# A change to a kernel

A Trainium2 kernel in raw Bass. Each change is traced through the code before it is run; then its result is given, and at the end why.

## The inputs

From the reference program:

~~~python
kernel_name = 'mk_xattn_seq_d2_seqx_r4_e37ab4'
~~~

The reference program's inputs, by name, type and shape:

~~~text
x: float32 [32, 128, 512]
ctx_2048: float32 [32, 128, 512]
mask_Bx1xSxS2_ff0: float32 [32, 1, 128, 128]
L0_xattn_w_qk: float32 [128, 128]
L0_xattn_w_v: float32 [128, 128]
L0_xattn_b_v: float32 [128]
L0_xattn_w_t: float32 [128, 128]
L0_xattn_b_t: float32 [128]
L1_xattn_Wq: float32 [512, 512]
L1_xattn_bq: float32 [512]
L1_xattn_Wk: float32 [512, 128]
L1_xattn_bk: float32 [128]
L1_xattn_Wv: float32 [512, 128]
L1_xattn_bv: float32 [128]
L1_xattn_Wo: float32 [512, 512]
L1_xattn_bo: float32 [512]
L1_xattn_gamma: float32 [512]
L1_xattn_beta: float32 [512]
~~~

## The kernel

This version passes the check below. Parts that the changes do not touch are left out, as marked.

~~~python
from contextlib import ExitStack
import numpy as np
import concourse.bass as bass
from concourse import mybir
F32 = mybir.dt.float32
F32R = mybir.dt.float32r
I32 = mybir.dt.int32
ALU = mybir.AluOpType
ACT = mybir.ActivationFunctionType
AX = mybir.AxisListType
P = 128
B = 32
PAIRS = B // 2
N = 512
KC = N // P
KV = 8
G = 4
# ... lines 18 to 25 left out
BW = P + 2
MROWS = 2 * G * 2
C_ID = 0
# ... lines 29 to 56 stand in the diff
    now = [n for n, s in uses if s in stages]
    before = [n for n, s in uses if s in stages_before]
    assert len(now) % slots == 0 and len(before) % slots == 0
    plan = {}
# ... lines 61 to 68 left out
def build_xattn(nc, x, ctx, mask, w_qk, w_v, w_t, b_t, Wq, Wk, Wv, Wo, bo, gamma, beta, columns, consts, out):
    es = ExitStack()
    with es:
        def sb(name, shape, dt=F32):
            return es.enter_context(nc.sbuf_tensor(name, shape, dt))
        def ps(name, shape):
            return es.enter_context(nc.psum_tensor(name, shape, F32))
        cst = sb("cst", [P, C_ALL])
        ident = cst[:, C_ID:C_ID + P]
        kvmask = cst[:, C_KVMASK:C_KVMASK + KV]
        ones_eo = cst[:, C_ONES:C_ONES + 4 * HD].rearrange("p (o c) -> p o c", o=2)
# ... lines 80 to 89 stand in the diff
        gram_h = sb("gram_h", [P, P], F32R)
        gram_l = sb("gram_l", [P, P], F32R)
        cw_h = sb("cw_h", [P, CW], F32R)
# ... lines 93 to 95 left out
        setup = att[:].rearrange("p a b n -> p (a b n)")
        cw_s = setup[:, 4 * N:4 * N + CW]
        wqk_s, wv_s, wt_s, wtT_s = (setup[:, 5 * N + n * P:5 * N + (n + 1) * P] for n in range(4))
# ... lines 99 to 136 left out
        qstack = sb("qstack", [P, KV // 2, 2, G, P], F32R)
        kstack = sb("kstack", [P, 2, KV, P], F32R)
        vts = sb("vts", [P, 2, P])
        v2 = sb("v2", [P, 2, KV, 2 * HD])
        qh = sb("qh", [P, 2, G, P], F32R)
        ql = sb("ql", [P, 2, G, P], F32R)
        maxima = sb("maxima", [P, 2, G * KV])
        mrow = sb("mrow", [P, 2, KV // 2, 2, 2 * G], F32R)
        mrep = sb("mrep", [2 * G * KV, G, P], F32R)
        prob = sb("prob", [P, KV, G * P])
# ... lines 147 to 161 left out
        SEMS = dict(
            xh_done=2, x_split=2, yh_done=2, y_split=2, kb_done=2, kp_done=1, ta_done=4, tv_done=2, xrb_done=2, gam_done=2, out_ready=2, ln_var=6, ln_step=13,
            z_ps=2, tva_ps=8, et_ps=2, k_ps=1, v_ps=1, vt_ps=2, en_ps=8, b_ps=4,
            q_ps=4, r_ps=2, mx_ps=16, m_ps=2, st_ps=16, den_ps=2, o_ps=2, wo_ps=2,
# ... lines 166 to 168 left out
            x2_done=2, x2l_done=2, etl_done=2, kl_done=1, ql_done=4, max_done=16, mrow_done=4, mrep_done=2, dinv_done=2,
            at_done=2, atl_done=2, res_done=2, bns_done=2, ln_sums=1, ln_guess=1,
        )
        sem = {k: es.enter_context(nc.semaphore(k)) for k in SEMS}
        x_in = es.enter_context(nc.semaphore("x_in"))
# ... lines 174 to 179 stand in the diff
        wqk_in = es.enter_context(nc.semaphore("wqk_in"))
        w0_in = es.enter_context(nc.semaphore("layer0_weights_in"))
        wkv_in = es.enter_context(nc.semaphore("wkv_in"))
        wq_in = es.enter_context(nc.semaphore("wq_in"))
        wo_in = es.enter_context(nc.semaphore("wo_in"))
        rows_in = es.enter_context(nc.semaphore("rows_in"))
        allmask_in = es.enter_context(nc.semaphore("allmask_in"))
        setup_pe = es.enter_context(nc.semaphore("setup_pe"))
        setup_dve = es.enter_context(nc.semaphore("setup_dve"))
        cw_ready = es.enter_context(nc.semaphore("cw_ready"))
        wkv_high = es.enter_context(nc.semaphore("wkv_high"))
        wkv_ready = es.enter_context(nc.semaphore("wkv_ready"))
        wq_high = es.enter_context(nc.semaphore("wq_high"))
        wq_ready = es.enter_context(nc.semaphore("wq_ready"))
        wo_high = es.enter_context(nc.semaphore("wo_high"))
        wo_ready = es.enter_context(nc.semaphore("wo_ready"))
        mask_sums_done = es.enter_context(nc.semaphore("mask_sums_done"))
        flag_marks = es.enter_context(nc.semaphore("flag_marks"))
        flag_ps = es.enter_context(nc.semaphore("flag_ps"))
        last_rows = es.enter_context(nc.semaphore("last_rows"))
        flag_ready = es.enter_context(nc.semaphore("flag_ready"))
        zeros_ready = es.enter_context(nc.semaphore("zeros_ready"))
        def wait(eng, name, pair, n):
            value = pair * SEMS[name] + (n + 1)
            if isinstance(value, int) and value <= 0:
                return
            eng.wait_ge(sem[name], value)
        RELEASE = {}
        for j in range(2):
# ... lines 209 to 212 left out
            RELEASE[f"m{j}"] = ("mrep_done", j, 2)
# ... lines 214 to 241 left out
        block = es.enter_context(nc.Block())
        @block.sync
        def _(sp):
            def load_x(pair):
                sp.dma_start(xs[:], x[bass.ts(pair, 2)].rearrange("b c n -> c b n")).then_inc(x_in, 16)
            def load_y(pair):
                sp.dma_start(ys[:], ctx[bass.ts(pair, 2)].rearrange("b c n -> c b n")).then_inc(y_in, 16)
            def load_mask(pair):
                sp.dma_start(mk[:], mask[bass.ts(pair, 2)].rearrange("b o l s -> l (b o) s")).then_inc(mask_in, 16)
            def store(pair, j):
                sp.dma_start(out[bass.ds(pair * 2 + j, 1)].rearrange("b l h -> l b h"),
                             outb[:, j:j + 1, :]).then_inc(out_sem[j], 16)
            def stack_q(q):
                wait(sp, "ql_done", q, G - 1)
                wait(sp, "st_ps", q - 1, 15)
                for p in range(KV // 2):
# ... lines 258 to 268 stand in the diff
                wait(sp, "st_ps", i - 1, 15)
                for p in range(KV // 2):
                    rows, heads = slice(32 * p, 32 * p + 32), slice(2 * p, 2 * p + 2)
                    for part, src in enumerate((kbh[rows, :, heads], kbh[rows, :, heads], kpl[rows])):
                        sp.dma_start(kstack[32 * part:32 * part + 32, :, heads].bitcast(F32),
                                     src.bitcast(F32)).then_inc(kstack_in, 16)
            def iteration(i, load_next, s1, s2, s3, setup=False):
                if load_next:
                    wait(sp, "x_split", i, 1)
                    load_x(i + 1)
                if setup:
                    sp.dma_start(stage_w, Wq.rearrange("(k p) n -> p k n", p=P)).then_inc(wq_in, 16)
                    for dst, src in ((bo_b, bo), (gamma_b, gamma), (beta_b, beta)):
                        sp.dma_start(dst[:], src.partition_broadcast(P)).then_inc(rows_in, 16)
                    sp.wait_ge(mask_sums_done, 1)
# ... lines 284 to 290 stand in the diff
                            sp.wait_ge(last_rows, 3)
                        else:
                            wait(sp, "out_ready", i - 2, j)
                        store(i - 2, j)
                if s1:
                    if not isinstance(i, int) or i > 0:
# ... lines 297 to 306 stand in the diff
            load_x(0)
            sp.dma_start(cst[:], consts).then_inc(cst_in, 16)
            for dst, src in ((wt_s, w_t), (wv_s, w_v), (cols[:], columns),
                             (cb_s[:, A0:A0 + P], b_t.partition_broadcast(P))):
                sp.dma_start(dst, src).then_inc(w0_in, 16)
            load_y(0)
            sp.dma_start(stage_kv[:, 0], Wk.rearrange("(k p) n -> p k n", p=P)).then_inc(wkv_in, 16)
            sp.dma_start(stage_kv[:, 1], Wv.rearrange("(k p) n -> p k n", p=P)).then_inc(wkv_in, 16)
            sp.dma_start(all_masks, mask.rearrange("b o l s -> (b o l s)").rearrange("(p f) -> p f", p=P)
                         ).then_inc(allmask_in, 16)
            iteration(0, True, True, False, False, setup=True)
            iteration(1, True, True, True, False)
            iteration(2, True, True, True, True)
            with sp.Fori(3, PAIRS - 1) as i:
# ... lines 321 to 324 left out
            for j in range(2):
                sp.wait_ge(out_sem[j], 16 * PAIRS)
        @block.gpsimd
        def _(pool):
            one_col = ones_eo[:, 0, 0:1].broadcast_to([P, N])
# ... lines 330 to 338 left out
            def split_y(i, j):
# ... lines 340 to 342 left out
                nc.gpsimd.tensor_tensor(yh[:, j], ys[:, j], one_col, ALU.mult).then_inc(sem["yh_done"], 1)
                wait(pool, "yh_done", i, j)
                nc.gpsimd.tensor_tensor(yl[:, j], ys[:, j], yh[:, j].bitcast(F32), ALU.subtract
# ... lines 346 to 352 stand in the diff
                                            kvmask.unsqueeze(2).broadcast_to(shape), ALU.mult
                                            ).then_inc(sem["kb_done"], 1)
                shape = [P, 2, 2, P]
                nc.gpsimd.tensor_tensor(kpl[:], kl[:].bitcast(F32).unsqueeze(2).broadcast_to(shape),
                                        parity.unsqueeze(1).unsqueeze(3).broadcast_to(shape), ALU.mult
                                        ).then_inc(sem["kp_done"], 1)
            def add_bias(i, j, h):
                wait(pool, "ta_raw", i, 4 * j + 2 * h + 1)
                part = ta[:, j, 2 * h:2 * h + 2]
                nc.gpsimd.tensor_tensor(part, part, cb_s[:].unsqueeze(1).broadcast_to([P, 2, CW]), ALU.add
                                        ).then_inc(sem["ta_done"], 1)
            def scale_values(i, j):
# ... lines 365 to 367 left out
                nc.gpsimd.tensor_tensor(part, part, rowinv[:, j].unsqueeze(2).broadcast_to([P, KC, BW]), ALU.mult
# ... lines 369 to 456 left out
        def _(pe):
            mm = nc.tensor.matmul
# ... lines 459 to 465 left out
            mm(outt[:, 0:P], b0_s.broadcast_to([P, P]), wtT_s, start=True, stop=True).then_inc(setup_pe, 1)
            pe.wait_ge(setup_dve, 3)
            def z_project(i, plan, j):
# ... lines 469 to 473 left out
                mm(o, gram_l[:], xh[:, j], start=False, stop=True).then_inc(sem["z_ps"], 1)
            def tva_project(i, plan, j, k):
# ... lines 476 to 481 left out
                mm(o[:, 0:X0], a, cw_l[:, 0:X0], start=False, stop=True).then_inc(sem["tva_ps"], 1)
            def energy(i, plan, j, n):
                name = f"en{j}{n}"
                if n == 0:
                    wait(pe, "zl_done", i, j)
                    wait(pe, "y_split", i, j)
                wait_slot(pe, plan, name, i)
                o = wide[:, slot(plan, name)]
                a, b = yh[:, j, bass.ts(n, P)], yl[:, j, bass.ts(n, P)]
                mm(o, a, zh[:, j], start=True, stop=False)
                mm(o, a, zl[:, j], start=False, stop=False)
                mm(o, b, zh[:, j], start=False, stop=True).then_inc(sem["en_ps"], 1)
            def attend(i, plan, j, h):
                name = f"b{j}{h}"
                if h == 0:
                    wait(pe, "tv_done", i, j)
                wait_slot(pe, plan, name, i)
                for half in range(2):
                    m = 2 * h + half
                    o = wide[:, slot(plan, name), half * 256:half * 256 + BW]
                    for n in range(KC):
                        last = mm(o, att[:, j, n, bass.ts(m, P)], ta[:, j, n, 0:BW], start=n == 0, stop=n == KC - 1)
                last.then_inc(sem["b_ps"], 1)
            def ctx_transpose(i, plan, j):
                name = f"et{j}"
                if j == 0:
                    pe.wait_ge(y_in, i * 16 + 16)
                wait_slot(pe, plan, name, i)
                for k in range(KC):
                    last = nc.tensor.transpose(gen[:, slot(plan, name), bass.ts(k, P)], ys[:, j, bass.ts(k, P)], ident)
                last.then_inc(sem["et_ps"], 1)
            def kv_project(i, plan, name, n, done):
                wait(pe, "etl_done", i, 1)
                wait_slot(pe, plan, name, i)
                o = gen[:, slot(plan, name), 0:2 * P]
                for k in range(KC):
                    mm(o, wkv_h[:, n, k], eth[:, k], start=k == 0, stop=False)
                    mm(o, wkv_h[:, n, k], etl[:, k], start=False, stop=False)
                    last = mm(o, wkv_l[:, n, k], eth[:, k], start=False, stop=k == KC - 1)
                last.then_inc(sem[done], 1)
# ... lines 522 to 526 left out
            def q_project(q, plan, i, g):
# ... lines 528 to 532 left out
                for k in range(KC):
                    mm(o, wq_h[:, k, g], x2h[:, k], start=k == 0, stop=False)
                    mm(o, wq_h[:, k, g], x2l[:, k], start=False, stop=False)
                    last = mm(o, wq_l[:, k, g], x2h[:, k], start=False, stop=k == KC - 1)
                last.then_inc(sem["q_ps"], 1)
            def residual_transpose(q, plan, i, j):
                name = f"r{j}"
                wait(pe, "x2_done", q, j)
                wait_slot(pe, plan, name, i)
                for k in range(KC):
                    last = nc.tensor.transpose(gen[:, slot(plan, name), bass.ts(k, P)], x2[:, k, j], ident)
                last.then_inc(sem["r_ps"], 1)
            def max_scores(q, plan, i, j, g, half, masked):
                name = f"mx{j}{g}{half}"
                if half == 0:
                    wait(pe, "ql_done", q, g)
                if g == 0 and half == 0:
                    wait(pe, "kb_done", q, j)
                wait_slot(pe, plan, name, i)
                o = wide[:, slot(plan, name)]
                last = mm(o, qh[:, j, g], kbh[:, j, 4 * half:4 * half + 4], start=True, stop=not masked)
                if masked:
                    last = mm(o, ident, mk[:, j].unsqueeze(1).broadcast_to([P, 4, P]), start=False, stop=True)
                last.then_inc(sem["mx_ps"], 1)
            def max_spread(q, plan, i, j):
                name = f"m{j}"
                wait(pe, "mrow_done", q, 2 * j + 1)
                wait_slot(pe, plan, name, i)
# ... lines 561 to 579 stand in the diff
            def weigh(q, j, dst, operand, done):
                wait(pe, "prob_done", q, 8 * j + 7)
                wait(pe, "at_done", q, j - 1)
                for odd in range(2):
                    for p in range(KV // 2):
                        last = mm(dst[32 * p:32 * p + 32, :], operand(2 * p + odd, odd), prob[:, 2 * p + odd],
                                  start=odd == 0, stop=odd == 1, tile_position=(0, 32 * p))
                last.then_inc(sem[done], 1)
            def denominators(q, j):
                weigh(q, j, den, lambda kv, odd: ones_eo[:, odd], "den_ps")
            def values(q, j):
                if j == 0:
                    wait(pe, "v2_done", q, 3)
                weigh(q, j, outt, lambda kv, odd: v2[:, j, kv], "o_ps")
            def out_project(q, plan, i, j):
                name = f"wo{j}"
                if isinstance(i, int) and i == 1 and j == 0:
# ... lines 597 to 600 left out
                for g in range(G):
                    mm(o, ath[:, g], wo_h[:, g], start=g == 0, stop=False)
                    mm(o, ath[:, g], wo_l[:, g], start=False, stop=False)
                    last = mm(o, atl[:, g], wo_h[:, g], start=False, stop=g == G - 1)
                last.then_inc(sem["wo_ps"], 1)
            def iteration(i, plan, s0, s1, s2, masked):
                q = i - 1
                def both_max_scores(j, g):
                    max_scores(q, plan, i, j, g, 0, masked)
                    max_scores(q, plan, i, j, g, 1, masked)
# ... lines 611 to 613 left out
                for n in range(3):
                    if s2:
                        q_project(q, plan, i, n)
                    if s1:
                        energy(i, plan, 0, n)
                    if s2 and n > 0:
                        both_max_scores(0, n - 1)
                if s2:
                    q_project(q, plan, i, 3)
                for g in range(2, G):
                    if s1:
                        tva_project(i, plan, 1, 2 * g - 4)
                        tva_project(i, plan, 1, 2 * g - 3)
                    if s2:
                        both_max_scores(0, g)
                if s1:
# ... lines 630 to 685 stand in the diff
            pe.wait_ge(cw_ready, 1)
            iteration(0, FIRST, True, True, False, False)
            pe.wait_ge(flag_marks, 1)
            mm(den[0:1, 0:1], flag_col[:, 0:1], ones_eo[:, 0, 0:1], start=True, stop=False)
            mm(den[0:1, 0:1], flag_col[:, 1:2], ones_eo[:, 0, 0:1], start=False, stop=True).then_inc(flag_ps, 1)
# ... lines 691 to 693 left out
            def rest(masked):
                if masked:
                    pe.wait_ge(mask_in, 16)
                iteration(1, SECOND, True, True, True, masked)
                with pe.Fori(2, PAIRS - 1) as i:
                    if masked:
                        pe.wait_ge(mask_in, i * 16)
                    iteration(i, FULL, True, True, True, masked)
                if masked:
                    pe.wait_ge(mask_in, (PAIRS - 1) * 16)
                iteration(PAIRS - 1, NEXT_TO_LAST, False, True, True, masked)
                if masked:
                    pe.wait_ge(mask_in, PAIRS * 16)
                iteration(PAIRS, LAST, False, False, True, masked)
# ... lines 708 to 712 left out
        def _(act):
# ... lines 714 to 718 left out
            def exp_energy(i, plan, j, n):
                wait(act, "negmax_done", i, 4 * j + n)
                wait(act, "b_ps", i - 1, 2 * j + 1)
                nc.scalar.activation(att[:, j, n], wide[:, slot(plan, f"en{j}{n}")], exp_f,
                                     bias=negmax[:, j, n:n + 1], accum_out=rowsum[:, j, n:n + 1]
                                     ).then_inc(sem["exp_done"], 1)
# ... lines 725 to 730 left out
            def ctx_high(i, plan, j):
                wait(act, "et_ps", i, j)
                wait(act, "q_ps", i - 1, 3)
                nc.scalar.activation(eth[:, :, j], gen[:, slot(plan, f"et{j}")].rearrange("p (k s) -> p k s", k=KC),
                                     copy_f).then_inc(sem["eth_done"], 1)
            def k_high(i, plan):
                wait(act, "k_ps", i, 0)
                wait(act, "kb_done", i - 1, 1)
                nc.scalar.activation(kh[:], gen[:, slot(plan, "k"), 0:2 * P].rearrange("p (j s) -> p j s", j=2),
                                     ident_f, bias=bk_s).then_inc(sem["kh_done"], 1)
            def v_biased(i, plan):
                wait(act, "v_ps", i, 0)
                wait(act, "vt_ps", i - 1, 1)
                nc.scalar.activation(vts[:], gen[:, slot(plan, "v"), 0:2 * P].rearrange("p (j s) -> p j s", j=2),
                                     ident_f, bias=bv_s).then_inc(sem["vts_done"], 1)
# ... lines 746 to 753 left out
            def x2_high(i, j):
                wait(act, "x2_done", i, j)
                wait(act, "v_ps", i, 0)
                nc.scalar.activation(x2h[:, :, j], x2[:, :, j], copy_f).then_inc(sem["x2h_done"], 1)
            def q_high(q, plan, g):
                wait(act, "q_ps", q, g)
                wait(act, "st_ps", q - 1, 15)
                nc.scalar.activation(qh[:, :, g], gen[:, slot(plan, f"q{g}"), 0:2 * P].rearrange("p (j l) -> p j l", j=2),
                                     ident_f, bias=bq_s[:, g:g + 1]).then_inc(sem["qh_done"], 1)
            def residual(q, plan, j):
                wait(act, "r_ps", q, j)
                wait(act, "nrm_done", q - 1, j)
                nc.scalar.activation(res[:, j], gen[:, slot(plan, f"r{j}")], copy_f).then_inc(sem["xr_done"], 1)
            def exp_scores(q, plan, j, kv):
                wait(act, "st_ps", q, 8 * j + kv)
                if kv == 0:
                    wait(act, "o_ps", q, j - 1)
                    if isinstance(q, int) and q == 0 and j == 0:
                        act.wait_ge(wo_ready, 1)
                nc.scalar.activation(prob[:, kv], wide[:, slot(plan, f"st{j}{kv}")], exp_f
                                     ).then_inc(sem["prob_done"], 1)
            def at_high(q, j):
                wait(act, "at_done", q, j)
                wait(act, "wo_ps", q, j - 1)
                nc.scalar.activation(ath[:], at[:].rearrange("p (g l) -> p g l", g=G), copy_f
                                     ).then_inc(sem["ath_done"], 1)
            def normalise(q, j):
                wait(act, "ln_step", q, 12)
                store_before = q * 16
                if not isinstance(store_before, int) or store_before > 0:
# ... lines 784 to 786 left out
            def sum_masks(half):
                act.wait_ge(allmask_in, 16)
                part = all_masks[:, half * B * P // 2:(half + 1) * B * P // 2]
                nc.scalar.activation(part, part, ACT.Abs, accum_out=mask_sums[:, half:half + 1]
                                     ).then_inc(mask_sums_done, 1)
            def iteration(i, plan, s0, s1, s2, s3, setup=False):
                q = i - 1
                if s2:
                    x2_high(q, 1)
# ... lines 796 to 798 left out
                for n in range(3):
                    if s2:
                        q_high(q, plan, n)
                    if s1:
                        exp_energy(i, plan, 0, n)
# ... lines 804 to 808 left out
                if s3:
                    normalise(i - 2, 0)
                    if s1 or s2:
# ... lines 812 to 853 stand in the diff
                if s1:
                    v_place(i, plan, 0)
                    v_place(i, plan, 1)
                if setup:
# ... lines 858 to 860 left out
                    sum_masks(1)
                    act.wait_ge(wo_in, 16)
# ... lines 863 to 870 stand in the diff
            iteration(0, FIRST, True, True, False, False, setup=True)
            iteration(1, SECOND, True, True, True, False)
# ... lines 873 to 879 left out
        def _(dve):
            tt, stt, cp = nc.vector.tensor_tensor, nc.vector.scalar_tensor_tensor, nc.vector.tensor_copy
# ... lines 882 to 886 left out
            cp(gram_h[:], gen[:, 0, 0:P]).then_inc(setup_dve, 1)
            cp(wtT_s, den[:, 0:P]).then_inc(setup_dve, 1)
# ... lines 889 to 891 left out
            cp(cw_s[:, X0:CW], ident)
            cp(cw_s[:, A0:X0], den[:, 0:P])
            dve.wait_ge(setup_pe, 2)
            cp(cb_s[:, 0:P], outt[:, 0:P])
            cp(cw_s[:, 0:P], wide[:, 0, 0:P]).then_inc(setup_dve, 1)
            dve.wait_ge(setup_dve, 4)
            cp(cw_h[:], cw_s).then_inc(setup_dve, 1)
# ... lines 899 to 908 stand in the diff
                tt(wkv_l[:], stage_kv, wkv_h[:].bitcast(F32), ALU.subtract).then_inc(wkv_ready, 1)
            def setup_query_weights():
# ... lines 911 to 927 left out
            def energy_max(i, plan, j, n):
                wait(dve, "en_ps", i, 4 * j + n)
                wait(dve, "exp_done", i - 1, 4 * j + n)
                nc.vector.tensor_reduce(negmax[:, j, n:n + 1], wide[:, slot(plan, f"en{j}{n}")],
                                        AX.X, ALU.max, negate=True).then_inc(sem["negmax_done"], 1)
            def row_inverse(i, j):
                wait(dve, "exp_done", i, 4 * j + 3)
                wait(dve, "tv_done", i - 1, j)
                nc.vector.reciprocal(rowinv[:, j], rowsum[:, j]).then_inc(sem["rowinv_done"], 1)
            def layer0_out(i, plan, j):
# ... lines 938 to 954 left out
            def x2_low(i, j):
                wait(dve, "x2h_done", i, j)
                wait(dve, "v_ps", i, 0)
                tt(x2l[:, :, j], x2[:, :, j], x2h[:, :, j].bitcast(F32), ALU.subtract).then_inc(sem["x2l_done"], 1)
            def ctx_low(i, plan, j):
                wait(dve, "eth_done", i, j)
                wait(dve, "q_ps", i - 1, 3)
                tt(etl[:, :, j], gen[:, slot(plan, f"et{j}")].rearrange("p (k s) -> p k s", k=KC),
                   eth[:, :, j].bitcast(F32), ALU.subtract).then_inc(sem["etl_done"], 1)
            def k_low(i, plan):
                wait(dve, "kh_done", i, 0)
                wait(dve, "kp_done", i - 1, 0)
                stt(kl[:], gen[:, slot(plan, "k"), 0:2 * P].rearrange("p (j s) -> p j s", j=2), bk_s,
                    kh[:].bitcast(F32), ALU.add, ALU.subtract).then_inc(sem["kl_done"], 1)
            def q_low(q, plan, g):
                wait(dve, "qh_done", q, g)
                wait(dve, "st_ps", q - 1, 15)
                stt(ql[:, :, g], gen[:, slot(plan, f"q{g}"), 0:2 * P].rearrange("p (j l) -> p j l", j=2),
                    bq_s[:, g:g + 1], qh[:, :, g].bitcast(F32), ALU.add, ALU.subtract).then_inc(sem["ql_done"], 1)
            def score_max(q, plan, j, g, half):
                wait(dve, "mx_ps", q, 8 * j + 2 * g + half)
                if g == 0 and half == 0:
                    wait(dve, "mrow_done", q - 1, 2 * j + 1)
                at_head = g * KV + 4 * half
                nc.vector.tensor_reduce(maxima[:, j, at_head:at_head + 4],
                                        wide[:, slot(plan, f"mx{j}{g}{half}")].rearrange("p (b s) -> p b s", s=P),
                                        AX.X, ALU.max, negate=True).then_inc(sem["max_done"], 1)
            def max_split(q, j):
# ... lines 983 to 986 left out
                cp(high, heads).then_inc(sem["mrow_done"], 1)
                wait(dve, "mrow_done", q, 2 * j)
# ... lines 989 to 995 stand in the diff
                wait(dve, "den_ps", q, j)
                wait(dve, "atl_done", q + j - 1, 1 - j)
# ... lines 998 to 1007 left out
            def residual_add(q, plan, j):
                wait(dve, "wo_ps", q, j)
                wait(dve, "xrb_done", q, j)
                tt(res[:, j], gen[:, slot(plan, f"wo{j}")], res[:, j], ALU.add).then_inc(sem["res_done"], 1)
            def row_statistics(q, j):
                wait(dve, "res_done", q, j)
                wait(dve, "ln_var", q - 1, 5)
                nc.vector.bn_stats(bns[:, j], res[:, j]).then_inc(sem["bns_done"], 1)
# ... lines 1016 to 1019 left out
            def finish_last_rows():
# ... lines 1021 to 1025 left out
                dve.wait_ge(last_rows, 1)
                tt(outb[:, 1], outb[:, 1], gamma_b[:], ALU.mult).then_inc(last_rows, 1)
                dve.wait_ge(last_rows, 2)
# ... lines 1029 to 1037 stand in the diff
                    residual_add(i - 2, FULL, 1)
                    row_statistics(i - 2, 1)
                for n in range(3):
                    if s2:
                        q_low(q, plan, n)
                    if s1:
                        energy_max(i, plan, 0, n)
# ... lines 1045 to 1092 stand in the diff
                if s2:
# ... lines 1094 to 1106 stand in the diff
            setup_flag_value()
            iteration(1, SECOND, True, True, True, False)
            iteration(2, FULL, True, True, True, True)
# ... lines 1110 to 1115 left out
def shape_constants():
    c = np.zeros((P, C_ALL), np.float32)
    c[:, C_ID:C_ID + P] = np.eye(P)
    for k in range(KV):
        c[HD * k:HD * (k + 1), C_KVMASK + k] = 1.0
        c[HD * k:HD * (k + 1), C_ODD + k % 2] = 1.0
# ... lines 1122 to 1125 left out
    for pair in range(KV // 2):
        for part in range(2):
            for g in range(G):
# ... lines 1129 to 1135 stand in the diff
def kernel(x, ctx_2048, mask_Bx1xSxS2_ff0, L0_xattn_w_qk, L0_xattn_w_v, L0_xattn_b_v, L0_xattn_w_t, L0_xattn_b_t,
           L1_xattn_Wq, L1_xattn_bq, L1_xattn_Wk, L1_xattn_bk, L1_xattn_Wv, L1_xattn_bv, L1_xattn_Wo, L1_xattn_bo,
           L1_xattn_gamma, L1_xattn_beta):
    import concourse.bacc as bacc
    from concourse.bass_utils import run_bass_kernel_spmd
    wq = np.asarray(L1_xattn_Wq).reshape(N, KV, G, HD).transpose(0, 2, 1, 3).reshape(N, N)
    wo = np.asarray(L1_xattn_Wo).reshape(KV, G, HD, N).transpose(1, 0, 2, 3).reshape(N, N)
    bq = np.asarray(L1_xattn_bq).reshape(KV, G, HD).transpose(0, 2, 1).reshape(P, G)
# ... lines 1144 to 1157 left out
~~~

## The check

Each version is built for the chip and then run in the instruction-level simulator with its race detector on. The run must end, and the outputs must be finite and agree with the reference within bounds. A version can fail by a data race, a semaphore race, a deadlock, NaN or inf, wrong values, a read of memory that it has not written, or a refusal by the build. The simulator fills memory that was never written with NaN and refuses most reads of bytes that still belong to an earlier tile.

## Change 1, to the kernel above

~~~diff
--- before.py
+++ after.py
@@ -29,28 +29,28 @@
 C_KVMASK = C_ID + P
 C_ONES = C_KVMASK + KV
 C_GMASK = C_ONES + 2 * 2 * HD
-C_SEL = C_GMASK + G
-C_ODD = C_SEL + KV
+C_ODD = C_GMASK + G
 C_MODD = C_ODD + 2
 C_LN = C_MODD + 2
 LN_CONSTANTS = (1.0 / N, LN_EPS, 0.25, -0.5, 1.5)
 C_ALL = C_LN + len(LN_CONSTANTS)
 GEN_USES = (
     [(f"q{g}", 2) for g in range(G)]
-    + [("m0", 2), ("r0", 2), ("r1", 2), ("m1", 2)]
-    + [("et0", 1), ("et1", 1), ("wo0", 2), ("k", 1), ("v", 1), ("z0", 0), ("z1", 0)]
-    + [("vt0", 1), ("vt1", 1), ("wo1", 2)]
+    + [("m0", 2), ("et0", 1), ("et1", 1), ("r0", 2), ("r1", 2)]
+    + [("k", 1), ("v", 1), ("m1", 2)]
+    + [("z0", 0), ("z1", 0), ("wo0", 2), ("vt0", 1), ("vt1", 1), ("wo1", 2)]
 )
 WIDE_USES = (
     [(f"tva0{k}", 1) for k in range(KC)]
     + [("en00", 1), ("en01", 1), ("mx000", 2), ("mx001", 2), ("en02", 1), ("mx010", 2), ("mx011", 2)]
     + [("tva10", 1), ("tva11", 1), ("mx020", 2), ("mx021", 2), ("tva12", 1), ("tva13", 1)]
-    + [("mx030", 2), ("mx031", 2), ("en03", 1), ("en10", 1), ("mx100", 2), ("mx101", 2)]
-    + [u for kv in range(6) for u in ((f"st0{kv}", 2), (f"mx1{(kv + 2) // 2}{kv % 2}", 2))]
-    + [("st06", 2), ("st07", 2)]
-    + [("en11", 1)] + [(f"st1{kv}", 2) for kv in range(4)]
-    + [("en12", 1), ("en13", 1)] + [(f"st1{kv}", 2) for kv in range(4, KV)]
-    + [(f"b{j}{h}", 1) for j in range(2) for h in range(2)]
+    + [("mx030", 2), ("mx031", 2), ("en03", 1), ("en10", 1)]
+    + [("mx100", 2), ("mx101", 2), ("mx110", 2), ("mx111", 2)]
+    + [("st00", 2), ("st01", 2), ("en11", 1), ("mx120", 2), ("mx121", 2)]
+    + [("st02", 2), ("st03", 2), ("en12", 1), ("mx130", 2), ("mx131", 2)]
+    + [("st04", 2), ("st05", 2), ("en13", 1), ("st06", 2), ("st07", 2)]
+    + [(f"st1{kv}", 2) for kv in range(4)] + [("b00", 1), ("b01", 1)]
+    + [(f"st1{kv}", 2) for kv in range(4, KV)] + [("b10", 1), ("b11", 1)]
 )
 GEN_SLOTS, WIDE_SLOTS = 2, 4
 def ring(uses, slots, stages, stages_before):
@@ -80,10 +80,8 @@
         gmask = cst[0:64, C_GMASK:C_GMASK + G]
         parity = cst[:, C_ODD:C_ODD + 2]
         row_parity = cst[96:96 + MROWS, C_MODD:C_MODD + 2]
-        sel_f = cst[0:64, C_SEL:C_SEL + KV]
         per_n, ln_eps, quarter, minus_half, three_halves = (
             cst[:, c:c + 1].broadcast_to([P, 2]) for c in range(C_LN, C_ALL))
-        sel = sb("sel", [2 * G * KV, KV], F32R)
         ident_r = sb("ident_r", [P, P], F32R)
         cols = sb("cols", [P, G + 3])
         bq_raw, bk_s, bv_s, b0_s = cols[:, 0:G], cols[:, G:G + 1], cols[:, G + 1:G + 2], cols[:, G + 2:G + 3]
@@ -174,6 +172,7 @@
         y_in = es.enter_context(nc.semaphore("y_in"))
         mask_in = es.enter_context(nc.semaphore("mask_in"))
         qstack_in = [es.enter_context(nc.semaphore(f"qstack_in{p}")) for p in range(KV // 2)]
+        maxrow_in = [[es.enter_context(nc.semaphore(f"maxrow_in{j}{p}")) for p in range(KV // 2)] for j in range(2)]
         kstack_in = es.enter_context(nc.semaphore("kstack_in"))
         out_sem = [es.enter_context(nc.semaphore(f"out_done{j}")) for j in range(2)]
         cst_in = es.enter_context(nc.semaphore("constants_in"))
@@ -258,11 +257,11 @@
                     for part, src in enumerate((qh, ql, qh)):
                         sp.dma_start(qstack[32 * part:32 * part + 32, p].bitcast(F32),
                                      src[32 * p:32 * p + 32].bitcast(F32)).then_inc(qstack_in[p], 16)
-            def stack_maxima(q):
-                wait(sp, "mrep_done", q, 1)
+            def stack_maxima(q, j):
+                wait(sp, "mrep_done", q, j)
                 for p in range(KV // 2):
-                    sp.dma_start(qstack[96:96 + MROWS, p, 1].bitcast(F32),
-                                 mrep[MROWS * p:MROWS * (p + 1)].bitcast(F32)).then_inc(qstack_in[p], 16)
+                    sp.dma_start(qstack[96:96 + MROWS, p, j].bitcast(F32),
+                                 mrep[MROWS * p:MROWS * (p + 1)].bitcast(F32)).then_inc(maxrow_in[j][p], 16)
             def stack_k(i):
                 wait(sp, "kb_done", i, 1)
                 wait(sp, "kp_done", i, 0)
@@ -284,7 +283,13 @@
                     sp.dma_start(stage_o, Wo.rearrange("(g p) n -> p g n", g=G)).then_inc(wo_in, 16)
                 if s2:
                     stack_q(i - 1)
-                    stack_maxima(i - 1)
+                    stack_maxima(i - 1, 0)
+                if load_next:
+                    wait(sp, "y_split", i, 1)
+                    wait(sp, "et_ps", i, 1)
+                    load_y(i + 1)
+                if s2:
+                    stack_maxima(i - 1, 1)
                 if s3:
                     for j in range(2):
                         if j == 1 and isinstance(i, int) and i == PAIRS + 1:
@@ -297,10 +302,6 @@
                         sp.wait_ge(mask_in, i * 16)
                     wait(sp, "st_ps", i - 1, 15)
                     load_mask(i)
-                if load_next:
-                    wait(sp, "y_split", i, 1)
-                    wait(sp, "et_ps", i, 1)
-                    load_y(i + 1)
                 if s1:
                     stack_k(i)
             sp.dma_start(wqk_s, w_qk).then_inc(wqk_in, 16)
@@ -346,7 +347,8 @@
                                         ).then_inc(sem["y_split"], 1)
             def spread_k(i):
                 wait(pool, "kl_done", i, 0)
-                wait(pool, "st_ps", i - 1, 15)
+                wait(pool, "mx_ps", i - 1, 15)
+                wait(pool, "st_ps", i - 1, 0)
                 for j in range(2):
                     shape = [P, KV, P]
                     nc.gpsimd.tensor_tensor(kbh[:, j], kh[:, j].bitcast(F32).unsqueeze(1).broadcast_to(shape),
@@ -561,19 +563,16 @@
                 mm(gen[0:64, slot(plan, name)], mrow[:, j].rearrange("p a t m -> p (a t m)"), ident_r[:].unsqueeze(1).broadcast_to([P, G, P]), start=True, stop=True).then_inc(sem["m_ps"], 1)
             def scores(q, plan, i, j, kv, masked):
                 name = f"st{j}{kv}"
-                if kv == 0:
-                    wait(pe, "mrep_done", q, j)
                 if j == 0 and kv == 0:
                     pe.wait_ge(kstack_in, (q + 1) * 16 * 3 * (KV // 2))
                 if kv % 2 == 0:
-                    pe.wait_ge(qstack_in[kv // 2], q * 16 * 4 + 16 * (3 + j))
+                    if j == 0:
+                        pe.wait_ge(qstack_in[kv // 2], (q + 1) * 16 * 3)
+                    pe.wait_ge(maxrow_in[j][kv // 2], (q + 1) * 16)
                 wait_slot(pe, plan, name, i)
                 o = wide[:, slot(plan, name)]
-                rows = 96 + j * MROWS
-                last = mm(o, kstack[0:rows, j, kv], qstack[0:rows, kv // 2, j], start=True, stop=j == 1 and not masked)
-                if j == 0:
-                    last = mm(o, sel[:, kv:kv + 1].broadcast_to([2 * G * KV, P]), mrep[:], start=False,
-                              stop=not masked)
+                rows = 96 + MROWS
+                last = mm(o, kstack[0:rows, j, kv], qstack[0:rows, kv // 2, j], start=True, stop=not masked)
                 if masked:
                     last = mm(o, mk[:, j], ident.unsqueeze(1).broadcast_to([P, G, P]), start=False, stop=True)
                 last.then_inc(sem["st_ps"], 1)
@@ -630,56 +629,65 @@
                     energy(i, plan, 0, 3)
                     energy(i, plan, 1, 0)
                 if s2:
+                    both_max_scores(1, 0)
                     max_spread(q, plan, i, 0)
+                if s1:
+                    ctx_transpose(i, plan, 0)
+                    ctx_transpose(i, plan, 1)
+                if s2:
+                    both_max_scores(1, 1)
                     residual_transpose(q, plan, i, 0)
-                    both_max_scores(1, 0)
-                    for kv in range(6):
-                        scores(q, plan, i, 0, kv, masked)
-                        if kv == 0:
-                            residual_transpose(q, plan, i, 1)
-                        max_scores(q, plan, i, 1, (kv + 2) // 2, kv % 2, masked)
+                    residual_transpose(q, plan, i, 1)
+                    scores(q, plan, i, 0, 0, masked)
+                    scores(q, plan, i, 0, 1, masked)
+                if s1:
+                    energy(i, plan, 1, 1)
+                if s2:
+                    both_max_scores(1, 2)
+                if s1:
+                    if isinstance(i, int) and i == 0:
+                        pe.wait_ge(wkv_ready, 1)
+                    kv_project(i, plan, "k", 0, "k_ps")
+                if s2:
+                    scores(q, plan, i, 0, 2, masked)
+                    scores(q, plan, i, 0, 3, masked)
+                if s1:
+                    energy(i, plan, 1, 2)
+                if s2:
+                    both_max_scores(1, 3)
+                if s1:
+                    kv_project(i, plan, "v", 1, "v_ps")
+                if s2:
+                    scores(q, plan, i, 0, 4, masked)
+                    scores(q, plan, i, 0, 5, masked)
+                if s1:
+                    energy(i, plan, 1, 3)
+                if s2:
+                    max_spread(q, plan, i, 1)
                     scores(q, plan, i, 0, 6, masked)
                     scores(q, plan, i, 0, 7, masked)
-                if s1:
-                    energy(i, plan, 1, 1)
-                if s2:
-                    max_spread(q, plan, i, 1)
                     denominators(q, 0)
                     values(q, 0)
                     for kv in range(4):
                         scores(q, plan, i, 1, kv, masked)
                 if s1:
-                    ctx_transpose(i, plan, 0)
-                    ctx_transpose(i, plan, 1)
-                    energy(i, plan, 1, 2)
-                    energy(i, plan, 1, 3)
-                if s2:
-                    scores(q, plan, i, 1, 4, masked)
-                    scores(q, plan, i, 1, 5, masked)
-                    if s1:
-                        out_project(q, plan, i, 0)
-                    scores(q, plan, i, 1, 6, masked)
-                    scores(q, plan, i, 1, 7, masked)
-                if s1:
-                    if isinstance(i, int) and i == 0:
-                        pe.wait_ge(wkv_ready, 1)
-                    kv_project(i, plan, "k", 0, "k_ps")
-                    kv_project(i, plan, "v", 1, "v_ps")
-                if s2:
-                    denominators(q, 1)
+                    attend(i, plan, 0, 0)
+                    attend(i, plan, 0, 1)
+                if s2:
+                    for kv in range(4, KV):
+                        scores(q, plan, i, 1, kv, masked)
                 if s0:
                     z_project(i, plan, 0)
                     z_project(i, plan, 1)
                 if s2:
+                    out_project(q, plan, i, 0)
+                    denominators(q, 1)
                     values(q, 1)
-                    if not s1:
-                        out_project(q, plan, i, 0)
                 if s1:
                     v_transpose(i, plan, 0)
                     v_transpose(i, plan, 1)
-                    for j in range(2):
-                        attend(i, plan, j, 0)
-                        attend(i, plan, j, 1)
+                    attend(i, plan, 1, 0)
+                    attend(i, plan, 1, 1)
                 if s2:
                     out_project(q, plan, i, 1)
             iteration(-1, START, True, False, False, False)
@@ -812,42 +820,41 @@
                         normalise(i - 2, 1)
                 if s1:
                     exp_energy(i, plan, 0, 3)
+                    exp_energy(i, plan, 1, 0)
+                    ctx_high(i, plan, 0)
+                    ctx_high(i, plan, 1)
                 if s2:
                     residual(q, plan, 0)
-                if s1:
-                    exp_energy(i, plan, 1, 0)
-                if s2:
+                    residual(q, plan, 1)
                     exp_scores(q, plan, 0, 0)
-                    residual(q, plan, 1)
-                    for kv in range(1, KV):
-                        exp_scores(q, plan, 0, kv)
+                    exp_scores(q, plan, 0, 1)
                 if s1:
                     exp_energy(i, plan, 1, 1)
-                if s2:
+                if setup:
+                    sum_masks(0)
+                if s1:
+                    k_high(i, plan)
+                if s2:
+                    exp_scores(q, plan, 0, 2)
+                    exp_scores(q, plan, 0, 3)
+                if s1:
+                    exp_energy(i, plan, 1, 2)
+                    v_biased(i, plan)
+                if s2:
+                    exp_scores(q, plan, 0, 4)
+                    exp_scores(q, plan, 0, 5)
+                if s1:
+                    exp_energy(i, plan, 1, 3)
+                if s2:
+                    exp_scores(q, plan, 0, 6)
+                    exp_scores(q, plan, 0, 7)
                     for kv in range(4):
                         exp_scores(q, plan, 1, kv)
-                if s1:
-                    ctx_high(i, plan, 0)
-                if s2 and s1:
                     at_high(q, 0)
-                if s1:
-                    ctx_high(i, plan, 1)
-                if s2:
-                    exp_scores(q, plan, 1, 4)
-                    exp_scores(q, plan, 1, 5)
-                if s1:
-                    exp_energy(i, plan, 1, 2)
-                    exp_energy(i, plan, 1, 3)
-                if s2:
-                    exp_scores(q, plan, 1, 6)
-                    exp_scores(q, plan, 1, 7)
-                if s2 and not s1:
-                    at_high(q, 0)
-                if setup:
-                    sum_masks(0)
-                if s1:
-                    k_high(i, plan)
-                    v_biased(i, plan)
+                    for kv in range(4, KV):
+                        exp_scores(q, plan, 1, kv)
+                if s1:
+                    x2_high(i, 0)
                 if s0:
                     z_high(i, plan, 0)
                     z_high(i, plan, 1)
@@ -863,8 +870,6 @@
                     nc.scalar.activation(wo_h[:], stage_o, copy_f).then_inc(wo_high, 1)
                 if s2:
                     at_high(q, 1)
-                if s1:
-                    x2_high(i, 0)
             act.wait_ge(w0_in, 16 * 4)
             act.wait_ge(zeros_ready, 1)
             iteration(-1, START, True, False, False, False)
@@ -899,10 +904,10 @@
             dve.wait_ge(setup_dve, 5)
             tt(cw_l[:], cw_s, cw_h[:].bitcast(F32), ALU.subtract).then_inc(cw_ready, 1)
             def setup_kv_weights():
-                cp(sel[:], sel_f)
                 cp(ident_r[:], ident)
-                cp(kstack[96:96 + MROWS, 1].rearrange("m (p o) s -> m p o s", o=2),
-                   row_parity.unsqueeze(1).unsqueeze(3).broadcast_to([MROWS, KV // 2, 2, P]))
+                for j in range(2):
+                    cp(kstack[96:96 + MROWS, j].rearrange("m (p o) s -> m p o s", o=2),
+                       row_parity.unsqueeze(1).unsqueeze(3).broadcast_to([MROWS, KV // 2, 2, P]))
                 dve.wait_ge(wkv_in, 16 * 2)
                 cp(wkv_h[:], stage_kv).then_inc(wkv_high, 1)
                 dve.wait_ge(wkv_high, 1)
@@ -989,7 +994,11 @@
                 tt(low, heads, high.bitcast(F32), ALU.subtract).then_inc(sem["mrow_done"], 1)
             def max_rows(q, plan, j):
                 wait(dve, "m_ps", q, j)
-                wait(dve, "st_ps", q, 8 * j - 1)
+                if j == 0:
+                    wait(dve, "st_ps", q - 1, 15)
+                else:
+                    for p in range(KV // 2):
+                        dve.wait_ge(maxrow_in[0][p], (q + 1) * 16)
                 tt(mrep[:], gen[0:64, slot(plan, f"m{j}")].rearrange("p (g l) -> p g l", g=G),
                    gmask.unsqueeze(2).broadcast_to([64, G, P]), ALU.mult).then_inc(sem["mrep_done"], 1)
             def inverse_denominators(q, j):
@@ -1029,9 +1038,9 @@
                 tt(outb[:, 1], outb[:, 1], beta_b[:], ALU.add).then_inc(last_rows, 1)
             def iteration(i, plan, s0, s1, s2, s3, setup=False):
                 q = i - 1
-                def both_score_max(g):
-                    score_max(q, plan, 0, g, 0)
-                    score_max(q, plan, 0, g, 1)
+                def both_score_max(j, g):
+                    score_max(q, plan, j, g, 0)
+                    score_max(q, plan, j, g, 1)
                 if s2:
                     x2_low(q, 1)
                 if s3:
@@ -1045,48 +1054,55 @@
                     if s3 and n == 0:
                         root_guess(i - 2)
                     if s2 and n > 0:
-                        both_score_max(n - 1)
+                        both_score_max(0, n - 1)
                 if s2:
                     q_low(q, plan, 3)
-                    both_score_max(2)
-                    both_score_max(3)
+                    both_score_max(0, 2)
+                    both_score_max(0, 3)
                     max_split(q, 0)
                 if s1:
                     energy_max(i, plan, 0, 3)
+                    energy_max(i, plan, 1, 0)
                 if s2:
                     max_rows(q, plan, 0)
                 if s1:
-                    energy_max(i, plan, 1, 0)
-                if s1:
                     row_inverse(i, 0)
-                if s2:
-                    for kv in range(KV):
-                        score_max(q, plan, 1, kv // 2, kv % 2)
+                    ctx_low(i, plan, 0)
+                if s2:
+                    both_score_max(1, 0)
+                if s1:
+                    ctx_low(i, plan, 1)
+                if s2:
+                    both_score_max(1, 1)
+                if s1:
+                    energy_max(i, plan, 1, 1)
+                if s2:
+                    both_score_max(1, 2)
+                if s1:
+                    k_low(i, plan)
+                    energy_max(i, plan, 1, 2)
+                if s2:
+                    both_score_max(1, 3)
                     max_split(q, 1)
                 if s1:
-                    energy_max(i, plan, 1, 1)
+                    energy_max(i, plan, 1, 3)
                 if s2:
                     max_rows(q, plan, 1)
+                if s1:
+                    row_inverse(i, 1)
                 if s2:
                     inverse_denominators(q, 0)
                     weigh_out(q, 0)
-                if s1:
-                    ctx_low(i, plan, 0)
-                if s2:
                     at_low(q, 0)
                 if s1:
-                    energy_max(i, plan, 1, 2)
-                    energy_max(i, plan, 1, 3)
-                    ctx_low(i, plan, 1)
-                    row_inverse(i, 1)
-                if s2 and s1:
-                    residual_add(q, plan, 0)
-                    row_statistics(q, 0)
-                if s1:
-                    k_low(i, plan)
+                    layer0_out(i, plan, 0)
+                    x2_low(i, 0)
                 if s0:
                     z_low(i, plan, 0)
                     z_low(i, plan, 1)
+                if s2:
+                    residual_add(q, plan, 0)
+                    row_statistics(q, 0)
                 if setup:
                     setup_query_weights()
                     setup_flag_marks()
@@ -1094,13 +1110,8 @@
                     inverse_denominators(q, 1)
                     weigh_out(q, 1)
                     at_low(q, 1)
-                if s2 and not s1:
-                    residual_add(q, plan, 0)
-                    row_statistics(q, 0)
-                if s1:
-                    layer0_out(i, plan, 0)
+                if s1:
                     layer0_out(i, plan, 1)
-                    x2_low(i, 0)
             iteration(-1, START, True, False, False, False)
             setup_kv_weights()
             iteration(0, FIRST, True, True, False, False, setup=True)
@@ -1129,7 +1140,6 @@
                 for odd in range(2):
                     row = (part * G + g) * 2 + odd
                     c[pair * MROWS + row, C_GMASK + g] = 1.0
-                    c[pair * MROWS + row, C_SEL + 2 * pair + odd] = 1.0
                     c[3 * 32 + row, C_MODD + odd] = 1.0
     c[:, C_LN:C_ALL] = LN_CONSTANTS
     return c
~~~

### Trace

1. Hunks in order.
   - `C_SEL` is dropped. `GEN_USES` and `WIDE_USES` are reordered.
   - `sel_f` and `sel` are dropped. Eight semaphores `maxrow_in[j][p]` are added.
   - `stack_maxima(q, j)` now runs for both j. `load_y` moves between its two calls.
   - `spread_k` waits on `mx_ps` 15 and `st_ps` 0 instead of `st_ps` 15.
   - `scores` uses 112 rows for both j and loses the `sel` matmul and the `mrep_done` wait.
   - The PE, ACT and DVE iteration orders are rewritten.
   - `kstack[96:112, 0]` is filled. `max_rows` has new waits. The `C_SEL` fill goes.

2. Do the rings match PE order? GEN in PE order is q0-q3, m0, et0, et1, r0, r1, k, v, m1, z0, z1, wo0, vt0, vt1, wo1. That is the list. Stage counts are 2, 6 and 10, all divisible by 2.
   WIDE in PE order is tva00-03, en00, en01, mx00x, en02, mx01x, tva10-11, mx02x, tva12-13, mx03x, en03, en10, mx10x, mx11x, st00-01, en11, mx12x, st02-03, en12, mx13x, st04-05, en13, st06-07, st10-13, b00-01, st14-17, b10-11. It has 52 entries, 20 of stage 1 and 32 of stage 2, all divisible by 4. `residual_add(i - 2, FULL, 1)` reads wo1: index 17 in FULL, 15 in NEXT_TO_LAST, 9 in LAST, always slot 1.

3. Is the j=0 score still the same sum? `qstack[96:112, p, 0]` receives `mrep[16p:16p+16]`, and `kstack[96:112, 0]` holds `row_parity`, 1 where the row's odd bit equals kv % 2. The old `sel` column kv had ones in rows 16·pair+row with 2·pair+odd = kv, which is the same selection. Rows 0 to 95 come from the three DMA parts, so all 112 rows are written before use. The `start`/`stop` flags give one group.

4. Who orders the new parity rows? DVE writes `kstack[96:96 + MROWS, j]` before `wkv_high` and `wkv_ready`, and PE waits `wkv_ready` in iteration 0. The Trainium skill states that VectorE's queue is strict FIFO; the same-engine chain then ends at that later increment. DMA rows 0 to 95 are disjoint. Whether a staging view shares `kstack[:, 0]` is decided in left-out lines; nothing printed says it does.

5. Semaphore counts. `qstack_in[p]` gets 3·16 per q, and PE waits (q+1)·48: 48 at q=0, 384 at q=7, 768 at q=15. `maxrow_in[j][p]` gets 16 per q; PE waits (q+1)·16. Can q+1's increments meet q's wait? `stack_maxima(q+1, 0)` follows `stack_q(q+1)`, which waits `st_ps` q, 15, after PE's waits. DVE's own wait on `maxrow_in[0]` precedes its increment of `mrep_done` for q+1. Each wait asks for the full count, as the Trainium skill requires for DMA completion. No early pass.

6. `mrep` reuse. `max_rows(q, 0)` waits `st_ps` q-1, 15; those scores waited on all four `maxrow_in[1][p]`, so the earlier j=1 DMA reads have landed. `max_rows(q, 1)` waits all four `maxrow_in[0][p]`. PE no longer reads `mrep` at all, so the removed `mrep_done` wait protects nothing there. `qstack` row reuse is covered by SP's earlier `st_ps` wait.

7. Does the weaker `spread_k` wait expose `kbh` or `kpl`? Readers are `max_scores(i-1)` and the `stack_k(i-1)` DMAs. `mx_ps` value 16·i covers the first. `st_ps` (i-1, 0) is incremented after PE waited `kstack_in` at i·192, the full DMA count, which covers the second. For i=0 the values are 0 and -15, and `wait` returns. Closed.

8. Deadlock, GEN in a full iteration (slots alternate).
   - et1 needs m0 released by `max_rows(0)`, which DVE reaches before `ctx_low`.
   - r0 and r1 need `etl_done`; DVE does both before anything that depends on r.
   - k needs `residual(0)`, v needs `residual(1)`; ACT runs these right after `ctx_high`.
   - m1 needs `k_low`, which DVE has before `max_split(1)`.
   - z0 needs `v_biased`; z1 needs `max_rows(1)`.
   - wo0 and vt0 need `z_low`; vt1 needs `residual_add(q, 0)`, after `z_low`.
   - wo1 needs `v_place(0)`.

   No cycle is found.

9. Deadlock, WIDE, each use needing the one four earlier.
   - en11 (27) needs mx110 (23): DVE takes `both_score_max(1, 1)` before `energy_max` 11.
   - mx121 (29) needs st00 (25): ACT takes it before exp 11.
   - mx131 (34) needs st02 (30), which ACT reads after `k_high`; PE issues k before st02.
   - en13 (37) needs mx130 (33).
   - b00 (44) needs st10 (40), whose exp needs `o_ps` of `values(q, 0)`, already issued.
   - st16 (48) and st17 (49) need b00 and b01 through `layer0_out(i, 0)`. DVE is there after `at_low(q, 0)`, which needs ACT's `at_high(q, 0)`, placed after exp of st13 and before st14. ACT does not need st16 earlier.
   - `x2_low(i, 0)` waits `x2_high(i, 0)` after exp 17, and b0 is released before that.

   It drains.

10. SP: `stack_maxima(q, 1)` now sits behind `load_y`, which waits `y_split` i, 1 and `et_ps` i, 1. PE's en10 already requires that `y_split`, and et1 precedes st10, so st10 is not held by something behind it. The `ys` readers are both awaited. Pool's iteration order is left out; the waits of `spread_k` (`kl_done`, `mx_ps`, `st_ps` 0) all come before b00 on PE.

11. Edge iterations. In iteration 0, `sum_masks(0)` runs before `k_high`; SP waits `mask_sums_done` before `load_y(1)`, and nothing in `sum_masks(0)` needs that load. Early `x2_high(0, 0)` follows `layer0_out(0, 0)`, whose `attend` PE issues before z. In LAST, m1 needs r0, wo0 needs r1, wo1 needs m1, and st02 (16) needs st00 (12): all released in order. In NEXT_TO_LAST wo0 needs v, done.

12. Moved waits with buffer meaning. `x2_high` and `x2_low` wait `v_ps` i, still behind every `q_project(q)` on PE. `ctx_high` waits `q_ps` i-1, 3, still behind `kv_project(i-1)`. `v_transpose` still follows `values(q, 1)`. `exp_done`, `prob_done`, `st_ps`, `mx_ps` and `b_ps` keep their counting order.

13. Weighing. Every printed hazard closes. The riskiest new access is Pool's early overwrite of `kbh`, closed by `wait(pool, "mx_ps", i - 1, 15)` and by `wait(pool, "st_ps", i - 1, 0)` behind `kstack_in`. Residual doubt lies in left-out aliases and Pool's order. The forecast is a pass.

Verdict before the run: it passes the check (chance of passing: 82 in 100).

### Result

The version passed the check. It also gave the right result on a Trainium2 chip.

## Why change 1 passed

A near version deadlocked:

~~~text
DeadlockException: Deadlock detected!
simulate(): machine quiescent with 12 timeline(s) still parked — deadlock:
  Core 0: PE waits for DVE, DVE waits for PE.
  The program has branches, so an instruction said to be still to come may never run.
  Core 0: PE is stuck at I-2926 (Matmult, kernel.py:563): etl_done (Sem150) is 2 and must be >= 3. DVE I-5270 (TensorTensor, kernel.py:965) would add 1, but comes 4 instructions after I-5264, where DVE is stuck; 7 more instructions would add to it.
[cut]
~~~

From that version to this one:

~~~diff
--- before.py
+++ after.py
@@ -37,5 +37,5 @@
 GEN_USES = (
     [(f"q{g}", 2) for g in range(G)]
-    + [("et0", 1), ("et1", 1), ("m0", 2), ("r0", 2), ("r1", 2)]
+    + [("m0", 2), ("et0", 1), ("et1", 1), ("r0", 2), ("r1", 2)]
     + [("k", 1), ("v", 1), ("m1", 2)]
     + [("z0", 0), ("z1", 0), ("wo0", 2), ("vt0", 1), ("vt1", 1), ("wo1", 2)]
@@ -629,9 +629,11 @@
                     energy(i, plan, 0, 3)
                     energy(i, plan, 1, 0)
+                if s2:
+                    both_max_scores(1, 0)
+                    max_spread(q, plan, i, 0)
+                if s1:
                     ctx_transpose(i, plan, 0)
                     ctx_transpose(i, plan, 1)
                 if s2:
-                    max_spread(q, plan, i, 0)
-                    both_max_scores(1, 0)
                     both_max_scores(1, 1)
                     residual_transpose(q, plan, i, 0)
~~~

The version holds. The place closest to breaking is the two-slot `gen` ring around m0. In PE's `plan` order m0 is entry 4, et0 entry 5 and et1 entry 6. So in the ring m0 waits only for q2's release, and et1 is the use that waits for m0's `mrep_done`. DVE runs `max_rows(q, plan, 0)` before `ctx_low(i, plan, 0)`, which matches: m0, `mrep_done`, then `etl_done`.

The near version listed et0 and et1 first, making m0 entry 6, in the slot of et0, and PE issued `ctx_transpose` before `max_spread`. The message shows PE at the `max_spread` matmul with "etl_done (Sem150) is 2 and must be >= 3". That is pair 1, j=0: 1·2+1. The DVE TensorTensor named as still to come, at `ctx_low`, lies behind an instruction where DVE is stuck and waits for PE. Likely that is `max_rows(q, plan, 0)` waiting for `m_ps`, which only the stuck matmul can raise; the message does not name that wait.

The deciding rule comes from the code: a `gen` ring use waits for the release of the use two entries earlier, so that release must not sit, on DVE's queue, behind an instruction that needs the waiting use itself. That VectorE's queue is strict FIFO, and that matmuls start and complete in program order, is from the Trainium skill.

The trace in hindsight. Step 8 decided it: "et1 needs m0 released by `max_rows(0)`, which DVE reaches before `ctx_low`" is the very relation that the near version reversed. The recounts hold: 18 GEN uses (2, 6, 10), 52 WIDE uses (20, 32), `qstack_in` 48, 384 and 768, `kstack_in` i·192. Step 13 named Pool's overwrite of `kbh` as riskiest, whereas the near version broke in the GEN ring; the ring was still traced and closed. Step 4 left a possible alias of `kstack[:, 0]` open, and step 10 left Pool's iteration order open. The pass and the right result on a chip settle both for this version as run.

To carry over. When ring uses are reordered across engines, check for each use that the release it waits for does not sit, on the consumer's in-order queue, behind an instruction that needs the waiting use itself.
